# A change to a kernel

A Trainium2 kernel in Tile. Each change is traced through the code before it is run; then its result is given, and at the end why.

## The inputs

From the reference program:

~~~python
kernel_name = 'mk_prb_d1_jaxref_r8_dc11f1'
_drawn_inputs = setup_inputs
def setup_inputs(seed: int=0):
    np.random.seed(seed)
    _w = jnp.asarray
    def _L0_attn_setup():
        import jax, jax.numpy as jnp
        import numpy as np
        D_MODEL = 128
        SCALE = float(np.sqrt(D_MODEL))
        key = jax.random.key(seed)
        k1, k2, k3 = jax.random.split(key, 3)
        input_data = jax.random.normal(k1, (4, 256, D_MODEL), dtype=jnp.float32)
        qk = jax.random.normal(k2, (D_MODEL, D_MODEL), dtype=jnp.float32) / SCALE
        ov = jax.random.normal(k3, (D_MODEL, D_MODEL), dtype=jnp.float32) / SCALE
        return {'input_data': input_data, 'qk': qk, 'ov': ov}
    _L0_attn_in = _L0_attn_setup()
    def _L0_ffn_setup():
        import jax, jax.numpy as jnp
        import numpy as np
        B, S, D, F, E = (8, 128, 128, 512, 8)
        EPS = 1e-05
        key = jax.random.key(seed)
        ks = jax.random.split(key, 4)
        s = 0.02
        return {'input_features': jax.random.normal(ks[0], (B, S, D), jnp.float32), 'centroids': jax.random.normal(ks[1], (E, D), jnp.float32) * 0.1, 'ln_g': jnp.ones((E, D), jnp.float32), 'ln_b': jnp.zeros((E, D), jnp.float32), 'w1': jax.random.normal(ks[2], (E, D, F), jnp.float32) * s, 'b1': jnp.zeros((E, F), jnp.float32), 'w2': jax.random.normal(ks[3], (E, F, D), jnp.float32) * s, 'b2': jnp.zeros((E, D), jnp.float32)}
    _L0_ffn_in = _L0_ffn_setup()
    _d = {'L0_attn_input_data': _L0_attn_in['input_data'], 'L0_attn_qk': _L0_attn_in['qk'], 'L0_attn_ov': _L0_attn_in['ov'], 'L0_ffn_centroids': _L0_ffn_in['centroids'], 'L0_ffn_ln_g': _L0_ffn_in['ln_g'], 'L0_ffn_ln_b': _L0_ffn_in['ln_b'], 'L0_ffn_w1': _L0_ffn_in['w1'], 'L0_ffn_b1': _L0_ffn_in['b1'], 'L0_ffn_w2': _L0_ffn_in['w2'], 'L0_ffn_b2': _L0_ffn_in['b2']}
    _x0 = _d['L0_attn_input_data']
    _d['L0_attn_input_data'] = jax.random.normal(jax.random.fold_in(jax.random.key(seed), 1), (2, 2048, 128), dtype=_x0.dtype)
    del _x0
    return _d
def setup_inputs(seed=0):
    import zlib
    import numpy as np
    out = dict(_drawn_inputs(seed))
    spreads = {'L0_ffn_ln_g': (1.0, 0.6),
     'L0_ffn_ln_b': (0.0, 2.0),
     'L0_ffn_b1': (0.0, 0.635),
     'L0_ffn_b2': (0.0, 0.1)}
    factors = {}
    for name, (base, spread) in spreads.items():
        noise = np.random.default_rng([zlib.crc32(name.encode()), seed]).standard_normal(out[name].shape)
        drawn = base * np.exp(spread * noise) if base else spread * noise
        out[name] = jnp.asarray(drawn.astype(out[name].dtype))
    for name, factor in factors.items():
        out[name] = (out[name] * factor).astype(out[name].dtype)
    return out
~~~

## The kernel

This version passes the check below.

~~~python
from contextlib import ExitStack
import concourse.bass as bass
import concourse.tile as tile
from concourse import mybir
from concourse.masks import make_causal_mask, make_identity
from concourse._compat import with_exitstack
F32 = mybir.dt.float32
F16 = mybir.dt.float16
BF16 = mybir.dt.bfloat16
I32 = mybir.dt.int32
AF = mybir.ActivationFunctionType
ALU = mybir.AluOpType
AX = mybir.AxisListType
EPS = 1e-5
EXPONENT = 0x7F800000
@with_exitstack
def kernel_body(
    ctx: ExitStack,
    tc: tile.TileContext,
    x: bass.AP,
    qk: bass.AP,
    ov: bass.AP,
    centroids: bass.AP,
    ln_g: bass.AP,
    ln_b: bass.AP,
    w1: bass.AP,
    b1: bass.AP,
    w2: bass.AP,
    b2: bass.AP,
    out: bass.AP,
):
    nc = tc.nc
    B, S, D = x.shape
    E, _, F = w1.shape
    P = 128
    GT = 4
    G = GT * P
    NG = B * S // G
    GB = S // G
    NT = B * S // P
    NTOK = B * S
    NFC = F // P
    NDYN = NT - 1
    NTILE = E + NDYN
    W = 4 * F
    assert D == P and S % G == 0 and F == 512 and S <= 2048 and E == 8 and NT == 32
    XS = 1.0
    X2S = 1.0
    PS = 1.0
    const = ctx.enter_context(tc.tile_pool(name="const", bufs=1))
    whole = ctx.enter_context(tc.tile_pool(name="whole", bufs=NG))
    two = ctx.enter_context(tc.tile_pool(name="two", bufs=2))
    big = ctx.enter_context(tc.tile_pool(name="big", bufs=5))
    small = ctx.enter_context(tc.tile_pool(name="small", bufs=4))
    ps_mm = ctx.enter_context(tc.tile_pool(name="ps_mm", bufs=3, space=bass.MemoryType.PSUM))
    ps_sc = ctx.enter_context(tc.tile_pool(name="ps_sc", bufs=2, space=bass.MemoryType.PSUM))
    ps_o = ctx.enter_context(tc.tile_pool(name="ps_o", bufs=1, space=bass.MemoryType.PSUM))
    x2_d = nc.dram_tensor("x2_rows", (NTOK, 2 * D), F16, kind="Internal").ap()
    y_d = nc.dram_tensor("y_rows", (NTOK, D), F32, kind="Internal").ap()
    x_t = x.rearrange("b (g j p) d -> (b g) p j d", j=GT, p=P)
    out_t = out.rearrange("b (g j p) d -> (b g) p j d", j=GT, p=P)
    x2_t = x2_d.rearrange("(g j p) d -> g p j d", j=GT, p=P)
    y_t = y_d.rearrange("(g j p) d -> g p j d", j=GT, p=P)
    def flat(t):
        return t.rearrange("p a b -> p (a b)")
    def C(name, shape, dtype=F32):
        return const.tile(shape, dtype, tag=name, name=name)
    xs = [whole.tile([P, GT, D], F32, tag="x", name=f"x_{g}") for g in range(NG)]
    qk_sb = C("qk_sb", [P, D])
    cen = C("cen", [E, D])
    lnr = C("lnr", [E, 2, D])
    b1_sb = C("b1_sb", [E, F])
    b2_sb = C("b2_sb", [E, D])
    ov_sb = C("ov_sb", [P, D])
    nc.sync.dma_start(out=xs[0], in_=x_t[0])
    nc.scalar.dma_start(out=qk_sb, in_=qk)
    nc.scalar.dma_start(out=cen, in_=centroids)
    for g in range(1, NG):
        nc.sync.dma_start(out=xs[g], in_=x_t[g])
    nc.scalar.dma_start(out=lnr[:, 0, :], in_=ln_g)
    nc.scalar.dma_start(out=lnr[:, 1, :], in_=ln_b)
    nc.scalar.dma_start(out=b1_sb, in_=b1)
    nc.scalar.dma_start(out=b2_sb, in_=b2)
    nc.scalar.dma_start(out=ov_sb, in_=ov)
    raw = []
    for k in range(E // 2):
        t = big.tile([P, 8, G], F16, tag="pT", name=f"raw_{k}")
        raw.append(t.rearrange("p a b -> p (a b)").bitcast(F32).rearrange("p (e h f) -> p e h f", e=2, h=2))
    for e in range(E):
        r = raw[e // 2][:, e % 2]
        nc.sync.dma_start(out=r[:, 0, :], in_=w1[e])
        nc.sync.dma_start(
            out=r[:, 1, :].rearrange("p (c d) -> p c d", c=NFC),
            in_=w2[e].rearrange("(c p) d -> p c d", p=P),
        )
    ident = C("ident", [P, P])
    make_identity(nc, ident)
    onesf = C("onesf", [P, P])
    nc.gpsimd.memset(onesf, 1.0)
    cmask = two.tile([P, P], F32, tag="tmpc", name="cmask")
    make_causal_mask(nc, cmask, mask_val=-1.0e30)
    identb = C("identb", [P, P], BF16)
    nc.scalar.copy(identb, ident)
    cmaskb = C("cmaskb", [P, P], BF16)
    nc.scalar.copy(cmaskb, cmask)
    onesb = C("onesb", [P, P], BF16)
    nc.gpsimd.memset(onesb, 1.0)
    def iota(name, shape, pattern, base=0, mult=0, dtype=F32):
        t = C(name, shape, dtype)
        nc.gpsimd.iota(
            t, pattern, base=base, channel_multiplier=mult, allow_small_or_imprecise_dtypes=True
        )
        return t
    tri = C("tri", [P, P], BF16)
    nc.gpsimd.affine_select(
        tri, onesb, pattern=[[1, P]], compare_op=ALU.is_gt, fill=0.0, base=0, channel_multiplier=-1
    )
    before = C("before", [NT, NT, E], BF16)
    nc.gpsimd.affine_select(
        before,
        onesb[0:NT, 0:1].unsqueeze(2).to_broadcast([NT, NT, E]),
        pattern=[[1, NT], [0, E]],
        compare_op=ALU.is_gt,
        fill=0.0,
        base=0,
        channel_multiplier=-1,
    )
    rev = iota("rev", [P, NT, E], [[0, NT], [-1, E]], base=E)
    cols = iota("cols", [P, P], [[1, P]], dtype=F16)
    tilenum = iota("tilenum", [P, NTILE], [[1, NTILE]], dtype=F16)
    tok = C("tok", [P, NT], F16)
    for h, (lo, base) in enumerate(((0, -NTOK // 2), (NT // 2, 1))):
        nc.gpsimd.iota(
            tok[:, lo : lo + NT // 2],
            [[P, NT // 2]],
            base=base,
            channel_multiplier=1,
            allow_small_or_imprecise_dtypes=True,
        )
    eP = iota("eP", [P, E], [[P, E]])
    ePrev = iota("ePrev", [P, E], [[-P, E]], base=(E - 1) * P)
    dynnum = iota("dynnum", [P, NDYN], [[1, NDYN]])
    lower = C("lower", [P, E, E])
    nc.gpsimd.affine_select(
        lower,
        onesf[:, 0 : E * E].rearrange("p (a b) -> p a b", a=E),
        pattern=[[1, E], [-1, E]],
        compare_op=ALU.is_gt,
        fill=0.0,
        base=0,
        channel_multiplier=0,
    )
    rowi = iota("rowi", [96, 1], [[0, 1]], mult=1, dtype=I32)
    nc.vector.tensor_scalar(rowi, rowi, 31, None, ALU.bitwise_and)
    rowf = C("rowf", [96, 1])
    nc.vector.tensor_copy(rowf, rowi)
    def mm(name, shape=None, dtype=F32):
        return ps_mm.tile(shape or [P, G], dtype, tag="mm", name=name)
    def rsqrt_guess(dst, src):
        nc.vector.tensor_scalar(
            dst.bitcast(I32), src.bitcast(I32), 1, None, ALU.arith_shift_right
        )
        nc.vector.tensor_scalar(
            dst.bitcast(I32), dst.bitcast(I32), -1.0, float(0x5F3759DF), ALU.mult, ALU.add
        )
    def rsqrt(dst, src, n, name):
        rsqrt_guess(dst, src)
        t = small.tile([P, n], F32, tag="newton", name=f"newton_{name}")
        for _ in range(3):
            nc.vector.scalar_tensor_tensor(t, dst, -0.5, dst, ALU.mult, ALU.mult)
            nc.vector.tensor_tensor(t, t, src, ALU.mult)
            nc.vector.scalar_tensor_tensor(dst, t, 1.5, dst, ALU.add, ALU.mult)
    def pow2(dst, squares, n, factor, name):
        t = small.tile([P, n], F32, tag="pw", name=f"pw_{name}")
        rsqrt_guess(t, squares)
        nc.vector.tensor_scalar(t.bitcast(I32), t.bitcast(I32), EXPONENT, None, ALU.bitwise_and)
        nc.vector.tensor_scalar(dst, t, factor, None, ALU.mult)
    tr = mm("ps_tr0")
    nc.tensor.transpose(tr[:, 0:E], cen, ident[:E, :E])
    cT = C("cT", [P, E])
    nc.vector.tensor_copy(cT, tr[:, 0:E])
    sq = small.tile([P, 2], F32, tag="sq", name="sq")
    junk = two.tile([P, F], BF16, tag="junk", name="junk_qk")
    nc.scalar.activation(junk[:, 0:D], qk_sb, AF.Square, accum_out=sq[:, 0:1])
    nc.scalar.activation(junk[:, 0:E], cT, AF.Square, accum_out=sq[:, 1:2])
    nrm = mm("ps_nrm0")
    nc.tensor.matmul(nrm[:, 0:2], lhsT=onesf, rhs=sq, start=True, stop=True)
    sqs = small.tile([P, 2], F32, tag="sqs", name="sqs")
    nc.vector.tensor_scalar(sqs, nrm[:, 0:2], 130.0, 1e-30, ALU.mult, ALU.max)
    s_qc = C("s_qc", [P, 2])
    pow2(s_qc, sqs, 2, 1024.0, "qc")
    inv_qc = C("inv_qc", [P, 2])
    nc.vector.reciprocal(inv_qc, s_qc)
    sscale = C("sscale", [P, 1])
    nc.vector.tensor_scalar(
        sscale, inv_qc[:, 0:1], 1.0 / (XS * XS * float(D) ** 0.5), None, ALU.mult
    )
    nascale = C("nascale", [P, 1])
    nc.vector.tensor_scalar(nascale, inv_qc[:, 1:2], -1.0 / XS, None, ALU.mult)
    qks = C("qks", [P, 2, D], F16)
    nc.scalar.activation(qks[:, 0, :], qk_sb, AF.Copy, scale=s_qc[:, 0:1])
    nc.vector.scalar_tensor_tensor(
        qks[:, 1, :], qk_sb, s_qc[:, 0:1], qks[:, 0, :], ALU.mult, ALU.subtract
    )
    cTs = C("cTs", [P, 2, E], F16)
    nc.vector.tensor_scalar(cTs[:, 0, :], cT, s_qc[:, 1:2], None, ALU.mult)
    nc.vector.scalar_tensor_tensor(
        cTs[:, 1, :], cT, s_qc[:, 1:2], cTs[:, 0, :], ALU.mult, ALU.subtract
    )
    ovs = C("ovs", [P, D])
    nc.scalar.mul(ovs, ov_sb, 1.0 / (PS * XS))
    routed = [False]
    load = {"a": 0.0, "v": 0.0, "g": 0.0}
    v, xnT, qT = ([None] * NG for _ in range(3))
    aff = C("aff", [P, NT, E])
    mv = C("mv", [P, NG, GT, 2])
    rstd = C("rstd", [P, NG, 2, GT])
    def moments(g0, g1):
        for g in range(g0, g1):
            st = small.tile([P, GT, 6], F32, tag="st", name=f"st_{g}")
            for j in range(GT):
                nc.vector.bn_stats(st[:, j, :], xs[g][:, j, :])
            for j in range(GT):
                nc.vector.bn_aggr(mv[:, g, j, :], st[:, j, :])
        n = g1 - g0
        ve = small.tile([P, n, 2, GT], F32, tag="ve", name=f"ve_{g0}")
        var = mv[:, g0:g1, :, 1]
        nc.vector.tensor_scalar(ve[:, :, 0, :], var, EPS, None, ALU.add)
        nc.vector.tensor_scalar(ve[:, :, 1, :], var, 1.0 + EPS, EPS * EPS, ALU.mult, ALU.add)
        rsqrt(
            rstd[:, g0:g1].rearrange("p g h j -> p (g h j)"),
            ve.rearrange("p g h j -> p (g h j)"),
            2 * GT * n,
            g0,
        )
    def normalize(g, dst, which):
        for j in range(GT):
            nc.vector.tensor_scalar(
                dst[:, j, :],
                xs[g][:, j, :],
                mv[:, g, j, 0:1],
                rstd[:, g, which, j : j + 1],
                ALU.subtract,
                ALU.mult,
            )
    def low(dst, src, hi, n=G):
        if not routed[0] and load["g"] + 1.1 <= load["v"] + 0.6:
            nc.gpsimd.tensor_tensor(dst, src, hi, ALU.subtract)
            load["g"] += 0.08 + 1.03 * n / G
        else:
            nc.vector.tensor_tensor(dst, src, hi, ALU.subtract)
            load["v"] += 0.08 + 0.52 * n / G
    def keys(g):
        xn = two.tile([P, GT, D], F32, tag="xn", name=f"xn_{g}", bufs=3)
        normalize(g, xn, 0)
        load["v"] += 1.0
        v[g] = whole.tile([P, 2, GT, D], F16, tag="v", name=f"v_{g}")
        nc.scalar.copy(v[g][:, 0], xn)
        low(v[g][:, 1], xn, v[g][:, 0])
        xnT[g] = whole.tile([P, 2, G], F16, tag="xnT", name=f"xnT_{g}")
        nc.sync.dma_start(
            out=xnT[g].rearrange("p h (j q) -> p (h j) q", j=GT),
            in_=v[g].rearrange("p h j d -> p (h j d)"),
            transpose=True,
        )
    def affinity(g):
        pa = mm(f"ps_a_{g}", [P, GT, 2, E])
        for j in range(GT):
            nc.tensor.matmul(
                flat(pa[:, j]),
                lhsT=xnT[g][:, 0, j * P : (j + 1) * P],
                rhs=flat(cTs),
                start=True,
                stop=False,
            )
            nc.tensor.matmul(
                pa[:, j, 0, :],
                lhsT=xnT[g][:, 1, j * P : (j + 1) * P],
                rhs=cTs[:, 0, :],
                start=False,
                stop=True,
            )
        af = aff[:, g * GT : (g + 1) * GT, :]
        nc.vector.tensor_copy(af, pa[:, :, 0, :])
        nc.vector.tensor_tensor(af, af, pa[:, :, 1, :], ALU.add)
    def rows2(g):
        xn2 = two.tile([P, GT, D], F32, tag="xn2", name=f"xn2_{g}")
        normalize(g, xn2, 1)
        load["v"] += 1.0
        x2 = two.tile([P, GT, 2, D], F16, tag="x2", name=f"x2_{g}")
        nc.scalar.copy(x2[:, :, 0, :], xn2)
        low(x2[:, :, 1, :], xn2, x2[:, :, 0, :])
        nc.sync.dma_start(out=x2_t[g], in_=x2.rearrange("p j h d -> p j (h d)"))
    def queries(g):
        pq = mm(f"ps_q_{g}")
        for i, (a, b) in enumerate(((0, 0), (0, 1), (1, 0))):
            nc.tensor.matmul(
                pq, lhsT=qks[:, a, :], rhs=xnT[g][:, b, :], start=i == 0, stop=i == 2
            )
        qT[g] = two.tile([P, 2, G], F16, tag="qT", name=f"qT_{g}")
        nc.scalar.copy(qT[g][:, 0, :], pq)
        nc.vector.tensor_tensor(qT[g][:, 1, :], pq, qT[g][:, 0, :], ALU.subtract)
    wres = C("wres", [P, E, W], F16)
    brow = C("brow", [96, F + D], BF16)
    inv_y = C("inv_y", [P, E])
    def weights():
        tr = mm("ps_tr1")
        nc.tensor.transpose(tr[:, 0:E], lnr[:, 0, :], ident[:E, :E])
        nc.tensor.transpose(tr[:, E : 2 * E], lnr[:, 1, :], ident[:E, :E])
        lnT = C("lnT", [P, 2, E])
        nc.vector.tensor_copy(lnT, tr[:, 0 : 2 * E].rearrange("p (a e) -> p a e", a=2))
        ssq = C("ssq", [P, 5, E])
        nc.vector.memset(ssq[:, 4, :], 0.0)
        for e in range(E):
            for h in range(2):
                junk = two.tile([P, F], BF16, tag="junk", name=f"junk_{e}_{h}")
                nc.scalar.activation(
                    junk,
                    raw[e // 2][:, e % 2, h, :],
                    AF.Square,
                    accum_out=ssq[:, 2 * h, e : e + 1],
                )
        g2 = small.tile([P, E], F32, tag="g2", name="g2")
        nc.vector.tensor_tensor(g2, lnT[:, 0, :], lnT[:, 0, :], ALU.mult)
        nc.vector.tensor_tensor(ssq[:, 1, :], ssq[:, 0, :], g2, ALU.mult)
        nc.vector.tensor_tensor(ssq[:, 3, :], lnT[:, 1, :], lnT[:, 1, :], ALU.mult)
        b1q = small.tile([E, 1], F32, tag="b1q", name="b1q")
        junk = two.tile([P, F], BF16, tag="junk", name="junk_b1")
        nc.scalar.activation(junk[0:E, :], b1_sb, AF.Square, accum_out=b1q)
        nc.vector.tensor_scalar(ssq[0:E, 4, :], ident[0:E, 0:E], b1q, None, ALU.mult)
        nrm = mm("ps_nrm1", [P, 5, E])
        nc.tensor.matmul(
            flat(nrm), lhsT=onesf, rhs=flat(ssq), start=True, stop=True
        )
        nr = small.tile([P, 5, E], F32, tag="nr", name="nr")
        nc.vector.tensor_copy(nr, nrm)
        bh = small.tile([P, 2, E], F32, tag="bh", name="bh")
        nc.vector.tensor_tensor(bh[:, 0, :], nr[:, 0, :], nr[:, 3, :], ALU.mult)
        nc.vector.scalar_tensor_tensor(
            bh[:, 0, :], nr[:, 1, :], 130.0, bh[:, 0, :], ALU.mult, ALU.add
        )
        nc.vector.tensor_tensor(bh[:, 0, :], bh[:, 0, :], nr[:, 4, :], ALU.add)
        nc.vector.tensor_scalar(bh[:, 0, :], bh[:, 0, :], 3.0, 1e-30, ALU.mult, ALU.max)
        nc.vector.tensor_scalar(bh[:, 1, :], nr[:, 2, :], 1e-30, None, ALU.max)
        sw = C("sw", [P, 2, E])
        pow2(flat(sw), flat(bh), 2 * E, 16384.0, "w")
        s1 = C("s1", [P, E])
        nc.vector.tensor_scalar(s1, sw[:, 0, :], 1.0 / X2S, None, ALU.mult)
        sy = C("sy", [P, E])
        nc.vector.tensor_tensor(sy, sw[:, 0, :], sw[:, 1, :], ALU.mult)
        nc.vector.reciprocal(inv_y, sy)
        gs = C("gs", [P, E])
        nc.vector.tensor_tensor(gs, lnT[:, 0, :], s1, ALU.mult)
        scol = C("scol", [E, 2])
        dia = small.tile([E, 2, E], F32, tag="dia", name="dia")
        nc.vector.tensor_tensor(dia[:, 0, :], ident[0:E, 0:E], sw[0:E, 0, :], ALU.mult)
        nc.vector.tensor_tensor(dia[:, 1, :], ident[0:E, 0:E], sy[0:E, :], ALU.mult)
        nc.vector.tensor_reduce(scol, dia, AX.X, ALU.add)
        bm = C("bm", [P, E, E])
        nc.vector.memset(bm, 0.0)
        nc.vector.tensor_copy(flat(bm)[:, 0 : E * E : E + 1], lnT[:, 1, :])
        pb = mm("ps_b1")
        for e in range(E):
            nc.tensor.matmul(
                pb[0:E, :],
                lhsT=bm[:, e, :],
                rhs=raw[e // 2][:, e % 2, 0, :],
                start=e == 0,
                stop=e == E - 1,
            )
        rows = C("rows", [E, F + D])
        nc.vector.tensor_tensor(rows[:, 0:F], pb[0:E, :], b1_sb, ALU.add)
        nc.vector.tensor_scalar(rows[:, 0:F], rows[:, 0:F], scol[:, 0:1], None, ALU.mult)
        nc.vector.tensor_scalar(rows[:, F : F + D], b2_sb, scol[:, 1:2], None, ALU.mult)
        nc.gpsimd.memset(brow, 0.0)
        for k in range(3):
            part = brow[32 * k : 32 * k + E, :]
            nc.vector.tensor_copy(part, rows)
            if k < 2:
                nc.vector.tensor_tensor(rows, rows, part, ALU.subtract)
        yield
        for e in range(E):
            r = raw[e // 2][:, e % 2]
            for h, sc in ((0, gs[:, e : e + 1]), (1, sw[:, 1, e : e + 1])):
                hi = wres[:, e, 2 * h * F : (2 * h + 1) * F]
                lo = wres[:, e, (2 * h + 1) * F : (2 * h + 2) * F]
                if h == 0:
                    nc.scalar.activation(hi, r[:, h, :], AF.Copy, scale=sc)
                    nc.vector.scalar_tensor_tensor(lo, r[:, h, :], sc, hi, ALU.mult, ALU.subtract)
                else:
                    nc.scalar.activation(r[:, h, :], r[:, h, :], AF.Copy, scale=sc)
                    nc.scalar.copy(hi, r[:, h, :])
                    nc.gpsimd.tensor_tensor(lo, r[:, h, :], hi, ALU.subtract)
    ids, sids = C("ids", [P, NTILE], I32), C("sids", [P, NTILE], I32)
    esi = C("esi", [P, NDYN], I32)
    sel = C("sel", [96, NTILE], BF16)
    alpha = C("alpha", [P, NT])
    def R(name, shape, dtype=F32):
        return const.tile(shape, dtype, tag=name, name=name)
    def route():
        mx = R("mx", [P, NT])
        nc.vector.tensor_reduce(mx, aff, AX.X, ALU.max)
        cand = R("cand", [P, NT, E])
        bc = lambda t: t.unsqueeze(2).to_broadcast([P, NT, E])
        nc.vector.tensor_tensor(cand, aff, bc(mx), ALU.is_equal)
        nc.vector.tensor_tensor(cand, cand, rev, ALU.mult)
        mc = R("mc", [P, NT])
        nc.vector.tensor_reduce(mc, cand, AX.X, ALU.max)
        oh = R("oh", [P, NT, E])
        nc.vector.tensor_tensor(oh, cand, bc(mc), ALU.is_equal)
        ohb = R("ohb", [P, NT, E], BF16)
        nc.vector.tensor_copy(ohb, oh)
        pc = mm("ps_cnt")
        for e in range(E):
            nc.tensor.matmul(
                pc[0:NT, e : e + 1], lhsT=ohb[:, :, e], rhs=onesb[:, 0:1], start=True, stop=True
            )
        cnt = R("cnt", [NT, E], BF16)
        nc.vector.tensor_copy(cnt, pc[0:NT, 0:E])
        cb = R("cb", [NT, NT, E], BF16)
        nc.vector.tensor_tensor(
            cb, before, cnt.unsqueeze(1).to_broadcast([NT, NT, E]), ALU.mult
        )
        pr = mm("ps_rank")
        nc.tensor.matmul(pr[:, 0 : NT * E], lhsT=tri, rhs=flat(ohb), start=True, stop=False)
        nc.tensor.matmul(
            pr[:, 0 : NT * E], lhsT=onesb[0:NT, :], rhs=flat(cb), start=False, stop=True
        )
        nc.tensor.matmul(
            pr[:, NT * E : NT * E + E], lhsT=onesb[0:NT, :], rhs=cnt, start=True, stop=True
        )
        ti = R("ti", [P, E], I32)
        nc.vector.tensor_scalar(
            ti, pr[:, NT * E : NT * E + E], -1.0, 0.0, ALU.add, ALU.max
        )
        nc.vector.tensor_scalar(ti, ti, 7, None, ALU.arith_shift_right)
        tv = R("tv", [P, E])
        nc.vector.tensor_copy(tv, ti)
        lo3 = R("lo3", [P, E, E])
        nc.vector.tensor_tensor(lo3, lower, tv.unsqueeze(1).to_broadcast([P, E, E]), ALU.mult)
        base = R("base", [P, E])
        nc.vector.tensor_reduce(base, lo3, AX.X, ALU.add)
        de = R("de", [P, E])
        nc.vector.scalar_tensor_tensor(de, base, float(P), ePrev, ALU.mult, ALU.add)
        rank = pr[:, 0 : NT * E].rearrange("p (t e) -> p t e", e=E)
        sl = R("sl", [P, NT, E])
        nc.vector.scalar_tensor_tensor(
            sl, rank, float(P), de.unsqueeze(1).to_broadcast([P, NT, E]), ALU.is_ge, ALU.mult
        )
        nc.vector.tensor_tensor(sl, sl, rank, ALU.add)
        nc.vector.tensor_tensor(
            sl, sl, eP.unsqueeze(1).to_broadcast([P, NT, E]), ALU.add
        )
        nc.vector.tensor_tensor(sl, sl, oh, ALU.mult)
        slot = R("slot", [P, NT])
        nc.vector.tensor_reduce(slot, sl, AX.X, ALU.add)
        sli = R("sli", [P, 3, NT], I32)
        nc.vector.tensor_copy(sli[:, 0, :], slot)
        nc.vector.tensor_scalar(sli[:, 1, :], sli[:, 0, :], P - 1, None, ALU.bitwise_and)
        nc.vector.tensor_scalar(sli[:, 2, :], sli[:, 0, :], 7, None, ALU.arith_shift_right)
        slb = R("slb", [P, 2, NT], F16)
        nc.vector.tensor_copy(slb, sli[:, 1:3, :])
        eqt = big.tile([P, NT, NTILE], F16, tag="p", name="eqt", bufs=3)
        val = big.tile([P, NT, NTILE], F16, tag="p", name="val", bufs=3)
        nc.vector.tensor_tensor(
            eqt,
            slb[:, 1, :].unsqueeze(2).to_broadcast([P, NT, NTILE]),
            tilenum.unsqueeze(1).to_broadcast([P, NT, NTILE]),
            ALU.is_equal,
        )
        nc.gpsimd.tensor_tensor(
            val, eqt, tok.unsqueeze(2).to_broadcast([P, NT, NTILE]), ALU.mult
        )
        eqr = big.tile([P, NT, P], F16, tag="pT", name="eqr")
        for k in range(4):
            ks = slice(8 * k, 8 * k + 8)
            nc.vector.tensor_tensor(
                eqr[:, ks, :],
                slb[:, 0, ks].unsqueeze(2).to_broadcast([P, 8, P]),
                cols.unsqueeze(1).to_broadcast([P, 8, P]),
                ALU.is_equal,
            )
        pi = mm("ps_ids")[:, 0:NTILE]
        for t in range(NT):
            nc.tensor.matmul(
                pi, lhsT=eqr[:, t, :], rhs=val[:, t, :], start=t == 0, stop=t == NT - 1
            )
        idf = R("idf", [P, 2, NTILE])
        nc.vector.tensor_scalar(idf[:, 0, :], pi, 0.0, -1.0, ALU.is_gt, ALU.mult)
        nc.vector.scalar_tensor_tensor(
            idf[:, 0, :], pi, float(NTOK // 2), idf[:, 0, :], ALU.add, ALU.add
        )
        nc.vector.tensor_copy(ids, idf[:, 0, :])
        nc.vector.tensor_scalar(idf[:, 1, :], pi, 0.0, 4.0 * NTOK, ALU.is_equal, ALU.mult)
        nc.vector.tensor_tensor(sids, idf[:, 0, :], idf[:, 1, :], ALU.add)
        inc = R("inc", [P, E])
        nc.vector.tensor_tensor(inc, base, tv, ALU.add)
        ge = R("ge", [P, NDYN, E])
        nc.vector.tensor_tensor(
            ge,
            dynnum.unsqueeze(2).to_broadcast([P, NDYN, E]),
            inc.unsqueeze(1).to_broadcast([P, NDYN, E]),
            ALU.is_ge,
        )
        esf = R("esf", [P, NTILE])
        nc.vector.tensor_copy(esf[:, 0:E], tilenum[:, 0:E])
        nc.vector.tensor_reduce(esf[:, E:NTILE], ge, AX.X, ALU.add)
        nc.vector.tensor_scalar(
            esf[:, E:NTILE], esf[:, E:NTILE], float(E - 1), None, ALU.min
        )
        nc.vector.tensor_copy(esi, esf[:, E:NTILE])
        nc.vector.tensor_scalar(sel, esf[0:96, :], rowf, None, ALU.is_equal)
        ex = R("ex", [P, NT])
        nc.scalar.activation(ex, mx, AF.Exp, scale=nascale)
        nc.vector.tensor_scalar(ex, ex, 1.0, None, ALU.add)
        nc.vector.reciprocal(ex, ex)
        nc.vector.tensor_tensor(
            cand, oh, inv_y.unsqueeze(1).to_broadcast([P, NT, E]), ALU.mult
        )
        nc.vector.tensor_reduce(alpha, cand, AX.X, ALU.add)
        nc.vector.tensor_tensor(alpha, alpha, ex, ALU.mult)
    xg, xT, wt, hid, yt = ({} for _ in range(5))
    def gather(u):
        xg[u] = small.tile([P, 2 * D], F16, tag="xg", name=f"xg_{u}", bufs=6)
        nc.gpsimd.indirect_dma_start(
            out=xg[u],
            out_offset=None,
            in_=x2_d,
            in_offset=bass.IndirectOffsetOnAxis(ap=ids[:, u : u + 1], axis=0),
        )
    def turn(u):
        xT[u] = small.tile([P, 2, P], F16, tag="xT", name=f"xT_{u}")
        nc.sync.dma_start(out=xT[u], in_=xg[u], transpose=True)
    def weigh(u):
        if u < E:
            wt[u] = wres[:, u, :]
        else:
            e = nc.values_load(
                esi[0:1, u - E : u - E + 1],
                engines=[mybir.EngineType.Activation],
                min_val=0,
                max_val=E - 1,
                skip_runtime_bounds_check_because="made on the chip, below 8",
            )
            wt[u] = small.tile([P, W], F16, tag="wt", name=f"wt_{u}", bufs=3)
            nc.scalar.dma_start(
                out=wt[u], in_=wres[:, bass.ds(e, 1), :].rearrange("p a b -> p (a b)")
            )
    def layer1(u):
        ph = mm(f"ps_h_{u}")
        w = wt[u]
        row = sel[:, u : u + 1].to_broadcast([96, P])
        for c in range(NFC):
            o = ph[:, c * P : (c + 1) * P]
            hi = w[:, c * P : (c + 1) * P]
            lo = w[:, F + c * P : F + (c + 1) * P]
            nc.tensor.matmul(o, lhsT=hi, rhs=xT[u][:, 0, :], start=True, stop=False)
            nc.tensor.matmul(o, lhsT=hi, rhs=xT[u][:, 1, :], start=False, stop=False)
            nc.tensor.matmul(o, lhsT=lo, rhs=xT[u][:, 0, :], start=False, stop=False)
            nc.tensor.matmul(
                o, lhsT=brow[:, c * P : (c + 1) * P], rhs=row, start=False, stop=True
            )
        hid[u] = two.tile([P, GT, 2, D], F16, tag="x2", name=f"hid_{u}").rearrange("p j h d -> p (j h d)").rearrange("p (a f) -> p a f", a=2)
        nc.scalar.activation(hid[u][:, 0, :], ph, AF.Relu)
        nc.vector.scalar_tensor_tensor(
            hid[u][:, 1, :], ph, 0.0, hid[u][:, 0, :], ALU.max, ALU.subtract
        )
    def layer2(u):
        py = mm(f"ps_y_{u}")
        w = wt[u]
        o = py[:, 0:D]
        for c in range(NFC):
            hi = hid[u][:, 0, c * P : (c + 1) * P]
            lo = hid[u][:, 1, c * P : (c + 1) * P]
            whi = w[:, 2 * F + c * D : 2 * F + (c + 1) * D]
            wlo = w[:, 3 * F + c * D : 3 * F + (c + 1) * D]
            nc.tensor.matmul(o, lhsT=hi, rhs=whi, start=c == 0, stop=False)
            nc.tensor.matmul(o, lhsT=hi, rhs=wlo, start=False, stop=False)
            nc.tensor.matmul(o, lhsT=lo, rhs=whi, start=False, stop=False)
        nc.tensor.matmul(
            o,
            lhsT=sel[:, u : u + 1].to_broadcast([96, P]),
            rhs=brow[:, F : F + D],
            start=False,
            stop=True,
        )
        yt[u] = small.tile([P, D], F32, tag="y", name=f"y_{u}")
        nc.scalar.copy(yt[u], o)
    def scatter(u):
        k = nc.gpsimd.indirect_dma_start(
            out=y_d,
            out_offset=bass.IndirectOffsetOnAxis(ap=sids[:, u : u + 1], axis=0),
            in_=yt[u],
            in_offset=None,
            bounds_check=NTOK - 1,
            oob_is_err=False,
        )
        ins = getattr(k, "ins", k)
        if u:
            tc.declare_no_dep(ins, group="scatter", reason="a token has one slot")
        tc.add_to_no_dep_group("scatter", ins)
    def residual(u):
        g, h = u // 2, u % 2
        if g < NG:
            nc.gpsimd.tensor_tensor(xs[g], xs[g], v[g][:, h], ALU.add)
    def collect(g):
        ys = two.tile([P, GT, D], F32, tag="xn", name=f"ys_{g}", bufs=3)
        nc.sync.dma_start(out=ys, in_=y_t[g])
        for j in range(GT):
            t = g * GT + j
            nc.vector.scalar_tensor_tensor(
                xs[g][:, j, :], ys[:, j, :], alpha[:, t : t + 1], xs[g][:, j, :], ALU.mult, ALU.add
            )
    pT, rden = {}, {}
    def scores(g, j):
        b0 = g // GB * GB
        nch = g - b0 + 1
        n = (g - b0) * G + (j + 1) * P
        nh = (nch + 1) // 2
        if j == 0:
            for c in range(nch):
                pT[g, c] = big.tile([P, 8, G], F16, tag="pT", name=f"pT_{g}_{c}")
            rden[g] = small.tile([P, GT], F32, tag="rden", name=f"rden_{g}")
        nm = small.tile([P, 4], F32, tag="nm", name=f"nm_{g}_{j}")
        halves = []
        for h in range(nh):
            m = min(2 * G, n - h * 2 * G)
            sc = ps_sc.tile([P, 2 * G], F32, tag="sc", name=f"ps_s_{g}_{j}_{h}")
            for k in range((m + G - 1) // G):
                wd = min(G, m - k * G)
                c = 2 * h + k
                o = sc[:, k * G : k * G + wd]
                diag = c == nch - 1
                for i, (a, b) in enumerate(((0, 0), (0, 1), (1, 0))):
                    nc.tensor.matmul(
                        o,
                        lhsT=qT[g][:, a, j * P : (j + 1) * P],
                        rhs=xnT[b0 + c][:, b, 0:wd],
                        start=i == 0,
                        stop=i == 2 and not diag,
                    )
                if diag:
                    nc.tensor.matmul(
                        sc[:, m - P : m], lhsT=identb, rhs=cmaskb, start=False, stop=True
                    )
            nc.vector.tensor_reduce(nm[:, h : h + 1], sc[:, 0:m], AX.X, ALU.max, negate=True)
            halves.append((sc, m))
            load["v"] += 0.1 + m / 960
            load["a"] += 0.4 + m / 1200
        if nh == 2:
            nc.vector.tensor_scalar(
                nm[:, 2:3], nm[:, 0:1], nm[:, 1:2], sscale[:, 0:1], ALU.min, ALU.mult
            )
        else:
            nc.vector.tensor_scalar(nm[:, 2:3], nm[:, 0:1], sscale[:, 0:1], None, ALU.mult)
        rs = small.tile([P, 2], F32, tag="rs", name=f"rs_{g}_{j}")
        for h, (sc, m) in enumerate(halves):
            p = big.tile([P, 2 * G], F32, tag="p", name=f"p_{g}_{j}_{h}", bufs=3)
            nc.scalar.activation(
                p[:, 0:m],
                sc[:, 0:m],
                AF.Exp,
                bias=nm[:, 2:3],
                scale=sscale[:, 0:1],
                accum_out=rs[:, h : h + 1],
            )
            for k in range((m + G - 1) // G):
                wd = min(G, m - k * G)
                c = 2 * h + k
                p16 = small.tile([P, 2 * G], F16, tag="p16", name=f"p16_{g}_{j}_{c}")
                nb = wd // P
                src = p[:, k * G : k * G + wd].rearrange("p (i q) -> p i q", q=P)
                both = p16[:, 0 : 2 * wd].rearrange("p (i h q) -> p i h q", h=2, q=P)
                hi, lo = both[:, :, 0, :], both[:, :, 1, :]
                if load["a"] + 0.52 <= load["v"] + 0.34:
                    nc.scalar.copy(hi, src)
                    load["a"] += 0.12 + 0.4 * wd / G
                else:
                    nc.vector.tensor_copy(hi, src)
                    load["v"] += 0.08 + 0.26 * wd / G
                low(lo, src, hi, wd)
                nc.sync.dma_start(
                    out=pT[g, c][:, 0 : 2 * nb, j * P : (j + 1) * P],
                    in_=p16[:, 0 : 2 * wd],
                    transpose=True,
                )
        if nh == 2:
            nc.vector.tensor_tensor(rs[:, 0:1], rs[:, 0:1], rs[:, 1:2], ALU.add)
        nc.vector.reciprocal(rden[g][:, j : j + 1], rs[:, 0:1])
    acc = {}
    def attend(g, c):
        b0 = g // GB * GB
        nch = g - b0 + 1
        if c == 0:
            acc[g] = ps_o.tile([P, G], F32, tag="o", name=f"ps_o_{g}")
        o = acc[g]
        for i in range(GT):
            q0 = i * P if c == nch - 1 else 0
            for k, (a, b) in enumerate(((0, 0), (0, 1), (1, 0))):
                nc.tensor.matmul(
                    o[:, q0:G],
                    lhsT=v[b0 + c][:, a, i, :],
                    rhs=pT[g, c][:, 2 * i + b, q0:G],
                    start=c == 0 and i == 0 and k == 0,
                    stop=c == nch - 1 and i == GT - 1 and k == 2,
                )
    def project(g):
        oT = flat(two.tile([P, GT, D], F32, tag="xn2", name=f"oT_{g}"))
        nc.scalar.copy(oT, acc[g])
        pz = mm(f"ps_z_{g}", [P, GT, D])
        for j in range(GT):
            nc.tensor.matmul(
                pz[:, j, :], lhsT=oT[:, j * P : (j + 1) * P], rhs=ovs, start=True, stop=True
            )
        for j in range(GT):
            nc.vector.scalar_tensor_tensor(
                xs[g][:, j, :], pz[:, j, :], rden[g][:, j : j + 1], xs[g][:, j, :], ALU.mult, ALU.add
            )
    def store(g):
        nc.sync.dma_start(out=out_t[g], in_=xs[g])
    order = list(range(GB)) + list(range(NG - 1, GB - 1, -1))
    steps = []
    prev = None
    for g in order + [None]:
        late = []
        if prev is not None:
            nch = prev % GB + 1
            late = [(1.3, lambda p=prev, c=c: attend(p, c)) for c in range(nch)]
            late.append((0.9, lambda p=prev: project(p)))
        if g is not None:
            cost = 0.65 * (g % GB + 0.6)
            for j in range(GT):
                steps.append((g, cost, lambda g=g, j=j: scores(g, j)))
                take = (len(late) + GT - 1 - j) // (GT - j)
                for cst, f in late[:take]:
                    steps.append((g, 2 * cst, f))
                late = late[take:]
        else:
            for cst, f in late:
                steps.append((None, 2 * cst, f))
        prev = g
    experts = []
    AHEAD = (5, 3, 1)
    for u in range(NTILE + 2):
        def step(u=u):
            for f, lag in (
                (gather, AHEAD[0]),
                (turn, AHEAD[1]),
                (weigh, AHEAD[2]),
                (layer1, 0),
                (layer2, -1),
                (scatter, -2),
                (residual, 0),
            ):
                for k in range(u + lag + 1) if u == 0 else (u + lag,):
                    if 0 <= k < NTILE:
                        f(k)
        experts.append(step)
    moments(0, 1)
    moments(1, 4)
    moments(4, 8)
    weights_steps = weights()
    for g in range(NG):
        keys(g)
    for g in range(NG):
        affinity(g)
    next(weights_steps)
    route()
    for g in range(NG):
        rows2(g)
    for _ in weights_steps:
        pass
    ready = set()
    start_at = 0.0
    at = 0
    total = sum(c for _, c, _ in steps)
    spent = 0.0
    LAST = 0.85
    for g, cost, f in steps:
        if g is not None and g not in ready:
            queries(g)
            ready.add(g)
        f()
        spent += cost
        if g != 0:
            if not routed[0]:
                routed[0] = True
                start_at = spent
            want = len(experts) * (spent - start_at) / (LAST * total - start_at)
            while at < len(experts) and at < want:
                experts[at]()
                at += 1
    for e in experts[at:]:
        e()
    for g in order:
        collect(g)
        store(g)
_INS = [
    "L0_attn_input_data",
    "L0_attn_qk",
    "L0_attn_ov",
    "L0_ffn_centroids",
    "L0_ffn_ln_g",
    "L0_ffn_ln_b",
    "L0_ffn_w1",
    "L0_ffn_b1",
    "L0_ffn_w2",
    "L0_ffn_b2",
]
_OUTS = [((2, 2048, 128), "float32")]
def kernel(**inputs):
    import numpy as _np
    import concourse.bacc as _bacc
    import concourse.tile as _tile
    from concourse import mybir as _mybir
    from concourse.bass_utils import run_bass_kernel_spmd as _run
    nc = _bacc.Bacc("TRN2", target_bir_lowering=False, num_devices=1)
    arrays, args = {}, []
    for name in _INS:
        a = _np.ascontiguousarray(inputs[name])
        arrays[f"in_{name}_dram"] = a
        args.append(nc.dram_tensor(f"in_{name}_dram", a.shape, _mybir.dt.from_np(a.dtype), kind="ExternalInput").ap())
    for i, (shape, dtype) in enumerate(_OUTS):
        dt = _mybir.dt.from_np(_np.dtype(dtype))
        args.append(nc.dram_tensor(f"out_{i}_dram", shape, dt, kind="ExternalOutput").ap())
    with _tile.TileContext(nc) as tc:
        kernel_body(tc, *args)
    r = _run(nc, [arrays], core_ids=[0])
    got = tuple(r.results[0][f"out_{i}_dram"] for i in range(len(_OUTS)))
    return got[0]
~~~

## The check

Each version is built for the chip and then run in the instruction-level simulator with its race detector on. The run must end, and the outputs must be finite and agree with the reference within bounds. A version can fail by a data race, a semaphore race, a deadlock, NaN or inf, wrong values, a read of memory that it has not written, or a refusal by the build. The simulator fills memory that was never written with NaN and refuses most reads of bytes that still belong to an earlier tile. Tile gives a tile its slot at its first write; tiles of one tag take their slots in the order in which the code first writes them, while other ready work may be reordered; a deadlock over slots is found when the kernel is built.

## Change 1, to the kernel above

~~~diff
--- before.py
+++ after.py
@@ -69,8 +69,7 @@
     qk_sb = C("qk_sb", [P, D])
     cen = C("cen", [E, D])
     lnr = C("lnr", [E, 2, D])
-    b1_sb = C("b1_sb", [E, F])
-    b2_sb = C("b2_sb", [E, D])
+    rows = C("rows", [E, F + D])
     ov_sb = C("ov_sb", [P, D])
     nc.sync.dma_start(out=xs[0], in_=x_t[0])
     nc.scalar.dma_start(out=qk_sb, in_=qk)
@@ -79,8 +78,8 @@
         nc.sync.dma_start(out=xs[g], in_=x_t[g])
     nc.scalar.dma_start(out=lnr[:, 0, :], in_=ln_g)
     nc.scalar.dma_start(out=lnr[:, 1, :], in_=ln_b)
-    nc.scalar.dma_start(out=b1_sb, in_=b1)
-    nc.scalar.dma_start(out=b2_sb, in_=b2)
+    nc.scalar.dma_start(out=rows[:, 0:F], in_=b1)
+    nc.scalar.dma_start(out=rows[:, F : F + D], in_=b2)
     nc.scalar.dma_start(out=ov_sb, in_=ov)
     raw = []
     for k in range(E // 2):
@@ -97,7 +96,7 @@
     make_identity(nc, ident)
     onesf = C("onesf", [P, P])
     nc.gpsimd.memset(onesf, 1.0)
-    cmask = two.tile([P, P], F32, tag="tmpc", name="cmask")
+    cmask = small.tile([P, D], F32, tag="y", name="cmask")
     make_causal_mask(nc, cmask, mask_val=-1.0e30)
     identb = C("identb", [P, P], BF16)
     nc.scalar.copy(identb, ident)
@@ -214,6 +213,7 @@
     v, xnT, qT = ([None] * NG for _ in range(3))
     aff = C("aff", [P, NT, E])
     mv = C("mv", [P, NG, GT, 2])
+    shift = C("shift", [P, NG, GT])
     rstd = C("rstd", [P, NG, 2, GT])
     def moments(g0, g1):
         for g in range(g0, g1):
@@ -232,6 +232,9 @@
             ve.rearrange("p g h j -> p (g h j)"),
             2 * GT * n,
             g0,
+        )
+        nc.vector.scalar_tensor_tensor(
+            shift[:, g0:g1, :], mv[:, g0:g1, :, 0], -1.0, rstd[:, g0:g1, 1, :], ALU.mult, ALU.mult
         )
     def normalize(g, dst, which):
         for j in range(GT):
@@ -285,8 +288,15 @@
         nc.vector.tensor_tensor(af, af, pa[:, :, 1, :], ALU.add)
     def rows2(g):
         xn2 = two.tile([P, GT, D], F32, tag="xn2", name=f"xn2_{g}")
-        normalize(g, xn2, 1)
-        load["v"] += 1.0
+        for j in range(GT):
+            nc.scalar.activation(
+                xn2[:, j, :],
+                xs[g][:, j, :],
+                AF.Identity,
+                bias=shift[:, g, j : j + 1],
+                scale=rstd[:, g, 1, j : j + 1],
+            )
+        load["a"] += 1.6
         x2 = two.tile([P, GT, 2, D], F16, tag="x2", name=f"x2_{g}")
         nc.scalar.copy(x2[:, :, 0, :], xn2)
         low(x2[:, :, 1, :], xn2, x2[:, :, 0, :])
@@ -326,7 +336,7 @@
         nc.vector.tensor_tensor(ssq[:, 3, :], lnT[:, 1, :], lnT[:, 1, :], ALU.mult)
         b1q = small.tile([E, 1], F32, tag="b1q", name="b1q")
         junk = two.tile([P, F], BF16, tag="junk", name="junk_b1")
-        nc.scalar.activation(junk[0:E, :], b1_sb, AF.Square, accum_out=b1q)
+        nc.scalar.activation(junk[0:E, :], rows[:, 0:F], AF.Square, accum_out=b1q)
         nc.vector.tensor_scalar(ssq[0:E, 4, :], ident[0:E, 0:E], b1q, None, ALU.mult)
         nrm = mm("ps_nrm1", [P, 5, E])
         nc.tensor.matmul(
@@ -368,10 +378,9 @@
                 start=e == 0,
                 stop=e == E - 1,
             )
-        rows = C("rows", [E, F + D])
-        nc.vector.tensor_tensor(rows[:, 0:F], pb[0:E, :], b1_sb, ALU.add)
+        nc.vector.tensor_tensor(rows[:, 0:F], pb[0:E, :], rows[:, 0:F], ALU.add)
         nc.vector.tensor_scalar(rows[:, 0:F], rows[:, 0:F], scol[:, 0:1], None, ALU.mult)
-        nc.vector.tensor_scalar(rows[:, F : F + D], b2_sb, scol[:, 1:2], None, ALU.mult)
+        nc.vector.tensor_scalar(rows[:, F : F + D], rows[:, F : F + D], scol[:, 1:2], None, ALU.mult)
         nc.gpsimd.memset(brow, 0.0)
         for k in range(3):
             part = brow[32 * k : 32 * k + E, :]
@@ -410,7 +419,7 @@
         nc.vector.tensor_tensor(oh, cand, bc(mc), ALU.is_equal)
         ohb = R("ohb", [P, NT, E], BF16)
         nc.vector.tensor_copy(ohb, oh)
-        pc = mm("ps_cnt")
+        pc = ps_o.tile([P, G], F32, tag="o", name="ps_cnt")
         for e in range(E):
             nc.tensor.matmul(
                 pc[0:NT, e : e + 1], lhsT=ohb[:, :, e], rhs=onesb[:, 0:1], start=True, stop=True
@@ -421,7 +430,7 @@
         nc.vector.tensor_tensor(
             cb, before, cnt.unsqueeze(1).to_broadcast([NT, NT, E]), ALU.mult
         )
-        pr = mm("ps_rank")
+        pr = ps_o.tile([P, G], F32, tag="o", name="ps_rank")
         nc.tensor.matmul(pr[:, 0 : NT * E], lhsT=tri, rhs=flat(ohb), start=True, stop=False)
         nc.tensor.matmul(
             pr[:, 0 : NT * E], lhsT=onesb[0:NT, :], rhs=flat(cb), start=False, stop=True
@@ -460,7 +469,9 @@
         nc.vector.tensor_scalar(sli[:, 2, :], sli[:, 0, :], 7, None, ALU.arith_shift_right)
         slb = R("slb", [P, 2, NT], F16)
         nc.vector.tensor_copy(slb, sli[:, 1:3, :])
-        eqt = big.tile([P, NT, NTILE], F16, tag="p", name="eqt", bufs=3)
+        eqt = small.tile([P, W], F16, tag="wt", name="eqt", bufs=3)[:, 0 : NT * NTILE].rearrange(
+            "p (t u) -> p t u", u=NTILE
+        )
         val = big.tile([P, NT, NTILE], F16, tag="p", name="val", bufs=3)
         nc.vector.tensor_tensor(
             eqt,
@@ -471,19 +482,21 @@
         nc.gpsimd.tensor_tensor(
             val, eqt, tok.unsqueeze(2).to_broadcast([P, NT, NTILE]), ALU.mult
         )
-        eqr = big.tile([P, NT, P], F16, tag="pT", name="eqr")
-        for k in range(4):
-            ks = slice(8 * k, 8 * k + 8)
+        HT = NT // 2
+        eqr = []
+        for k in range(2):
+            t = small.tile([P, W], F16, tag="wt", name=f"eqr_{k}", bufs=3)
+            eqr.append(t.rearrange("p (t q) -> p t q", q=P))
             nc.vector.tensor_tensor(
-                eqr[:, ks, :],
-                slb[:, 0, ks].unsqueeze(2).to_broadcast([P, 8, P]),
-                cols.unsqueeze(1).to_broadcast([P, 8, P]),
+                eqr[k],
+                slb[:, 0, k * HT : (k + 1) * HT].unsqueeze(2).to_broadcast([P, HT, P]),
+                cols.unsqueeze(1).to_broadcast([P, HT, P]),
                 ALU.is_equal,
             )
-        pi = mm("ps_ids")[:, 0:NTILE]
+        pi = ps_o.tile([P, G], F32, tag="o", name="ps_ids")[:, 0:NTILE]
         for t in range(NT):
             nc.tensor.matmul(
-                pi, lhsT=eqr[:, t, :], rhs=val[:, t, :], start=t == 0, stop=t == NT - 1
+                pi, lhsT=eqr[t // HT][:, t % HT, :], rhs=val[:, t, :], start=t == 0, stop=t == NT - 1
             )
         idf = R("idf", [P, 2, NTILE])
         nc.vector.tensor_scalar(idf[:, 0, :], pi, 0.0, -1.0, ALU.is_gt, ALU.mult)
@@ -729,7 +742,7 @@
             late.append((0.9, lambda p=prev: project(p)))
         if g is not None:
             cost = 0.65 * (g % GB + 0.6)
-            for j in range(GT):
+            for j in range(2 if g == 0 else 0, GT):
                 steps.append((g, cost, lambda g=g, j=j: scores(g, j)))
                 take = (len(late) + GT - 1 - j) // (GT - j)
                 for cst, f in late[:take]:
@@ -764,13 +777,16 @@
         keys(g)
     for g in range(NG):
         affinity(g)
+    queries(0)
+    scores(0, 0)
+    scores(0, 1)
+    route()
     next(weights_steps)
-    route()
     for g in range(NG):
         rows2(g)
     for _ in weights_steps:
         pass
-    ready = set()
+    ready = {0}
     start_at = 0.0
     at = 0
     total = sum(c for _, c, _ in steps)
~~~

### Trace

1. The diff, hunk by hunk.
   - Constants: `b1_sb` and `b2_sb` go; `rows` [8, 640] F32 comes early, and two DMAs fill its halves.
   - `cmask` moves from `two` tag `tmpc` to `small` tag `y`.
   - `shift` [P, 8, 4] is new and is written at the end of `moments`.
   - `rows2` normalizes on ScalarE with `AF.Identity`.
   - `weights`: the Square now reads `rows`, and the bias add and the scaling work in place on `rows`.
   - `route`: `ps_cnt`, `ps_rank` and `ps_ids` move from tag `mm` to tag `o` (one buffer). `eqt` and two `eqr` halves move to `small` tag `wt` (three buffers).
   - `steps`: group 0 starts at j = 2.
   - Main sequence: `queries(0)`, `scores(0, 0)`, `scores(0, 1)` and `route()` now come before `next(weights_steps)`; `ready` starts as {0}.

2. `rows`. The DMAs write `rows[:, 0:F]` and `rows[:, F : F + D]`, so columns 0..511 and 512..639, all 640. Does an in-place write destroy b1 before its last raw use? The Square with `accum_out=b1q` reads columns 0..511 first. The next access is `nc.vector.tensor_tensor(rows[:, 0:F], pb[0:E, :], rows[:, 0:F], ALU.add)`, with one PSUM input and one SBUF input, both fp32 and both starting at partition 0. The PSUM page allows one PSUM tensor input. Input and output cover identical elements, and a two-input op has no 2-port mode, so no half-offset overlap arises. The scaling of columns 512..639 is also an exact overlay. The in-place form holds.

3. `cmask` in tag `y`. Its shape [128, 128] F32 equals that of `yt[u]`. There are four slots: cmask takes one, y_0 to y_2 the others, and y_3 can take that of cmask once cmask is released. Its last reader is `nc.scalar.copy(cmaskb, cmask)`, at the very beginning. No cycle.

4. `shift`. For `moments(1, 4)`: `mv[:, 1:4, :, 0]` is [P, 3, 4], `rstd[:, 1:4, 1, :]` is [P, 3, 4], and the output is `shift[:, 1:4, :]`, the same shape. The value is -mean times rstd for `which` = 1, after `rsqrt` has filled `rstd`. The three calls cover groups 0, 1..3 and 4..7, so every column is written. `rows2` then computes x·rstd − mean·rstd, the same quantity as subtract-then-multiply to fp32 rounding. Bias and scale are [P, 1] operands, which the ScalarE page permits. These reads happen after `moments` in program order. Closed.

5. Tag `wt`. The slot is W = 2048 F16 elements. `eqt` takes NT·NTILE = 32·39 = 1248 of them; E + NDYN = 8 + 31 = 39 agrees. Each `eqr` half is 16·128 = 2048, exactly full. For t = 0 the matmul reads `eqr[0][:, 0, :]`; for t = 15 `eqr[0][:, 15, :]`; for t = 16 `eqr[1][:, 0, :]`; for t = 31 `eqr[1][:, 15, :]`. Each half is filled from `slb[:, 0, 0:16]` or `slb[:, 0, 16:32]`, which matches. The three allocations fill three slots; wt_8 comes with the experts, after `val` and the id matmuls have released them. No slot cycle.

6. Tag `o`, one bank. Order of first writes: ps_cnt, ps_rank, ps_ids, ps_o_0. ps_cnt is read by the copy to `cnt`, after which it is free; ps_rank is written from `cb` and `cnt`, both in SBUF. ps_rank's last read is `nc.vector.tensor_tensor(sl, sl, rank, ALU.add)`, and ps_ids depends on `slot`, which comes after it. `attend(0, 0)` is not issued until a later step. In ps_rank the third matmul's `start=True` comes after the first group's `stop=True`, so clearing bits across the bank loses no partial sum. The order stays acyclic.

7. Early scores. `queries(0)` reads `xnT[0]`, produced in `keys(0)`, and `qks`. `scores(0, 0)` has nch = 1 and n = 128; it allocates pT_0_0. Tag `pT` has five slots and `raw` holds four, which the weights have not yet released. Is a slot left? The fifth, previously taken by `eqr`, goes to pT_0_0. `scores(0, 1)` adds no pT tile. Tag `p` has three: p_0_0_0, p_0_1_0, val. All fit. Later, `scores(1, 0)` allocates pT_1_0 and pT_1_1, after the weights code has finished with `raw`. The removed j = 0 and 1 of group 0 are exactly those issued early; `ready = {0}` avoids a second `queries(0)`.

8. The new order of `route()`. Which tiles does `route` read that `weights` makes? `weights()` is a generator: `weights_steps = weights()` runs nothing of its body. The body up to `yield` runs only at `next(weights_steps)`. Reads in `route`: `aff` (from `affinity`), `rev`, `onesb`, `before`, `tri`, `lower`, `ePrev`, `eP`, `cols`, `tilenum`, `tok`, `dynnum`, `rowf`, `nascale`: all made earlier, before `moments`. One remains, near the end:
   `nc.vector.tensor_tensor(cand, oh, inv_y.unsqueeze(1).to_broadcast([P, NT, E]), ALU.mult)`.
   Who writes `inv_y`? It is declared by `inv_y = C("inv_y", [P, E])`, without contents. The only writer is `nc.vector.reciprocal(inv_y, sy)`, in `weights` before the `yield`.

9. Could Tile move that reciprocal ahead of the read? Dependencies come from the access history in the order in which instructions are traced. The trace now has the read of `inv_y` first and the reciprocal second, so the pair is a write after a read: the reciprocal must wait for the multiply, never the reverse. Before the change `next(weights_steps)` was called first, making it a read after a write. No earlier writer exists: `inv_y` has its own tag in `const` with one buffer and no memset. So the multiply reads 8 F32 values per partition that nothing has written, on every schedule. The tile has not even received its slot, since that comes with the first write.

10. Consequence if the read were carried out: the bytes hold NaN, `cand` becomes oh·NaN, `alpha` is its row sum, and `collect` multiplies `ys` by `alpha` into `xs[g]`, so the outputs would be NaN. The read of unwritten memory comes before any such value reaches an output.

11. Remaining places. `rows2` and the second part of the weights code still follow both. `wres`, `brow`, `sel` and `ids` are written before the experts run, which begin in the step loop. `low` during the early scores may choose GpSimd because `routed[0]` is False; its operands are SBUF tiles, so it is legal.

12. Weighing. Slots, shapes, PSUM use and in-place operands all close. The moved `route()` leaves `inv_y` read before its sole writer, and that is certain on every schedule. The forecast is a read of never-written memory. NaN in the outputs is the same fault seen later, and a complaint from the builder over a tile read before its first write is the next alternative.

Verdict before the run: it reads memory that it has not written, or goes out of bounds (chance of passing: 3 in 100).

### Result

The version read memory that it had not written, or went out of bounds.

~~~text
RuntimeError: Attempt to read data for sbuf tensor inv_y_209 (id: 59) accessed memory that's uninitialized
~~~

## Trying a fix

Steps 8 and 9 found this fault: `inv_y_209` in the message is the tile `inv_y`, read near the end of `route` before `next(weights_steps)` runs its only writer. The repair defers only the three `alpha` instructions, so routing still precedes the weights code.

~~~diff
--- before.py
+++ after.py
@@ -528,4 +528,5 @@
         nc.vector.tensor_scalar(ex, ex, 1.0, None, ALU.add)
         nc.vector.reciprocal(ex, ex)
+        yield
         nc.vector.tensor_tensor(
             cand, oh, inv_y.unsqueeze(1).to_broadcast([P, NT, E]), ALU.mult
@@ -781,6 +782,9 @@
     scores(0, 0)
     scores(0, 1)
-    route()
+    route_steps = route()
+    next(route_steps)
     next(weights_steps)
+    for _ in route_steps:
+        pass
     for g in range(NG):
         rows2(g)
~~~

The write of `inv_y` is now traced before its read, and the resumed `route` writes `alpha` long before `collect` reads it. `cand`, `oh` and `ex` have their own tags in `const`, so waiting across the `yield` costs no slot. The remaining risk is a second fault hidden by the first, in the early scores, the shared tag `o` or the ScalarE normalization; their counts close, so a pass is likely. Chance of passing: 88 in 100.

The patched version passed the check.

The run confirms that the patched version passes, so the early scores, tag `o` and the ScalarE normalization hold together, though no run tested any of them alone; it was not run on a chip. The patch cures the fault and adds no unneeded order. It gives up only the early making of `alpha`. Calling `next(weights_steps)` before `route()` would also mend the order, but would take back part of the change.

## Why change 1 failed

The rule: for most reads, this multiply's among them, a tile's bytes must have been written before the instruction reads them. It comes from the check, which refused this read of memory never written, and for two conflicting accesses of a tile, where no dependency is taken away, program order alone decides which access of the pair Tile puts first. In the kernel before the change the same lines were safe because `next(weights_steps)` stood before `route()`.

A chip would be harmed too (not run): the code orders the multiply before the reciprocal, so `alpha` would be formed from leftover bytes and scale every expert row in `collect`.

The trace in hindsight. Steps 8 and 9 decided it, and they hold on the sole writer and its place in the order.

False in step 8: "all made earlier, before `moments`". `aff` is in that list, and `affinity(g)` runs after all three `moments` calls, though still before `route()`.

Not borne out in step 9: "The tile has not even received its slot". The message reports a read of memory belonging to the tile, so the built program had an address for it; the message does not say when Tile gave the slot.

The result settles step 12's doubt: the build did not refuse, and the simulator met the unwritten read. The NaN path of step 10 was not run. The pass of the patched version agrees with steps 2 to 7 and 11 that their places raise no further fault under the check.

To carry over. When a call is moved ahead of a generator's `next()`, list every tile the moved function reads, down to its last lines, and find for each a writer traced earlier; declaring a tile or creating the generator writes nothing.
